# A change to a kernel

A Trainium2 kernel in Tile. Each change is traced through the code before it is run; then its result is given, and at the end why.

## The inputs

The reference program's inputs, by name, type and shape:

~~~text
L0_attn_x: float32 [1, 4096, 256]
L0_attn_Wq: float32 [256, 256]
L0_attn_bq: float32 [256]
L0_attn_Wk: float32 [256, 256]
L0_attn_bk: float32 [256]
L0_attn_Wv: float32 [256, 256]
L0_attn_bv: float32 [256]
L0_attn_Wo: float32 [256, 256]
L0_attn_bo: float32 [256]
L0_attn_dp_w1: float32 [256, 128]
L0_attn_dp_b1: float32 [128]
L0_attn_ln_g: float32 [128]
L0_attn_ln_b: float32 [128]
L0_attn_dp_w2: float32 [128, 1]
L0_attn_dp_b2: float32 [1]
L0_attn_g_w1: float32 [1, 16]
L0_attn_g_b1: float32 [16]
L0_attn_g_w2: float32 [16, 1]
L0_attn_g_b2: float32 [1]
L0_ffn_w_shared_in: float32 [256, 512]
L0_ffn_w_shared_out: float32 [256, 256]
L0_ffn_w1_shared: float32 [256, 512]
L0_ffn_w2: float32 [8, 256, 256]
L0_ffn_w_gate: float32 [256, 8]
L0_ffn_gate_bias: float32 [8]
L0_c: float32 [1, 256]
L0_wmod: float32 [256, 1536]
L1_attn_Wq: float32 [256, 256]
L1_attn_Wk: float32 [256, 256]
L1_attn_Wv: float32 [256, 256]
L1_attn_Wb: float32 [256, 4]
L1_attn_Wgamma: float32 [256, 4]
L1_attn_rot_logit: float32 [4]
L1_attn_conv_q: float32 [256, 4]
L1_attn_conv_k: float32 [256, 4]
L1_attn_conv_v: float32 [256, 4]
L1_attn_o_norm_w: float32 [64]
L1_attn_Wo: float32 [256, 256]
L1_attn_frac_conv_w: float32 [4, 256, 2]
L1_attn_frac_gate_w: float32 [256, 1]
L1_attn_frac_gate_b: float32 [1]
L1_attn_mixer_norm_w: float32 [256]
L1_ffn_weight_q: int8 [256, 256]
L1_ffn_weight_scale: float32 [256]
L1_ffn_bias: float32 [256]
L1_c: float32 [1, 256]
L1_wmod: float32 [256, 1536]
~~~

## The kernel

This version passes the check below. Parts that the changes do not touch are left out, as marked.

~~~python
from contextlib import ExitStack
import concourse.bass as bass
import concourse.tile as tile
from concourse import mybir
from concourse._compat import with_exitstack
F32 = mybir.dt.float32
F32R = mybir.dt.float32r
BF16 = mybir.dt.bfloat16
I8 = mybir.dt.int8
I32 = mybir.dt.int32
AF = mybir.ActivationFunctionType
ALU = mybir.AluOpType
AX = mybir.AxisListType
PSUM = bass.MemoryType.PSUM
P = 128
S = 4096
C = 256
NT = S // P
NB = S // 512
MASKED = -1e30
LN_EPS = 1e-5
# ... lines 22 to 24 left out
ROUND = 12582912.0
# ... lines 26 to 28 left out
K_N = K_RANK + 8
C_QK = 0
C_KQ = C_QK + P
C_N = C_KQ + P
D_INC = 0
# ... lines 34 to 42 stand in the diff
    a, b = i[:, None], i[None, :]
    chunk = (a // 32) == (b // 32)
    k = np.zeros((P, K_N), np.float32)
    k[:, K_ID : K_ID + P] = np.eye(P)
    k[:, K_ONE] = (i % 32) == 16
# ... lines 48 to 53 left out
    delta[:, D_CH : D_CH + 4] = ((i[:, None] // 32) == np.arange(4)[None, :]) / 32.0
# ... lines 55 to 60 left out
    trig = np.concatenate([np.cos(ang), np.sin(ang)], axis=1).astype(f)
    return {"const_k": k, "const_causal": causal, "const_delta": delta, "const_trig": trig}
class _Net:
# ... lines 64 to 66 left out
    def t(self, pool, shape, tag, dt=F32, bufs=None):
        self.n += 1
        more = {} if bufs is None else {"bufs": bufs}
        return pool.tile(shape, dt, tag=tag, name=f"{tag}_{self.n}", **more)
# ... lines 71 to 82 left out
    def power(self, pool, src, n, tag):
        r = self.t(pool, [P, n], tag)
        self.nc.gpsimd.tensor_tensor(r, src, self.mhalf[:, 0:n], ALU.pow)
        return r
    def normed(self, pool, srcs, width, tag):
        nc = self.nc
        st = self.t(pool, [P, 4, 6], tag + "st")
        mv = self.t(pool, [P, 4, 2], tag + "mv")
        for s in range(4):
            nc.vector.bn_stats(st[:, s, :], srcs[s])
            nc.vector.bn_aggr(mv[:, s, :], st[:, s, :])
        ve = self.t(pool, [P, 4], tag + "ve")
        nc.vector.tensor_scalar(ve, mv[:, :, 1], LN_EPS, None, ALU.add)
        rs = self.power(pool, ve, 4, tag + "rs")
        xn = self.t(pool, [P, 4, width], tag + "xn")
        for s in range(4):
            nc.vector.tensor_scalar(
                xn[:, s, :], srcs[s], mv[:, s, 0:1], rs[:, s : s + 1], ALU.subtract, ALU.mult
            )
        return xn
    def transposed(self, psum, tag, src, outs, scale, bias):
        nc = self.nc
        for k in range(2):
# ... lines 106 to 110 left out
            nc.scalar.activation(
                outs[k], ps, AF.Identity, bias=bias[:, k : k + 1], scale=scale[:, k : k + 1]
            )
    def mm(self, out, lhsT, rhs, start=True, skip=False):
        self.tc.keep_in_program_order(
            self.nc.tensor.matmul(out, lhsT, rhs, start=start, stop=True, skip_group_check=skip)
        )
    def setup(self):
# ... lines 119 to 123 left out
        self.identb = self.t(cp, [P, P], "identb", BF16)
        nc.vector.tensor_copy(self.identb, self.ident)
        self.mhalf = self.t(cp, [P, 8], "mhalf")
        nc.vector.memset(self.mhalf, -0.5)
        with self.tc.tile_pool(name="modw", bufs=2) as wp, self.tc.tile_pool(
# ... lines 129 to 142 left out
        ps = self.t(pp, [P, 8], "pc")
# ... lines 144 to 183 left out
    def attention(self):
# ... lines 185 to 188 left out
        for pair in self.kts:
# ... lines 190 to 196 left out
        wp = ap_
        causal = self.t(wp, [P, C_N], "causal", BF16)
        nc.gpsimd.dma_start(out=causal, in_=a["const_causal"])
        self.masks = []
        for at in (C_QK, C_KQ):
# ... lines 202 to 207 left out
        with ExitStack() as c:
# ... lines 209 to 211 left out
            self.small = e(tc.tile_pool(name="asmall", bufs=2))
            self.ps_e = e(tc.tile_pool(name="ps_e", bufs=3, space=PSUM))
            self.ps_m = e(tc.tile_pool(name="ps_m", bufs=2, space=PSUM))
            self.ps_o = e(tc.tile_pool(name="ps_o", bufs=1, space=PSUM))
            self.interleave([(g, T if g % 2 == 0 else NB - 1 - T) for g in range(4) for T in range(NB)])
    def interleave(self, steps):
# ... lines 218 to 240 left out
        for i, (g, T) in enumerate(steps):
# ... lines 242 to 249 left out
            for n in range(halves[i] // 2):
                for half in range(2):
                    made = next(main)
                    at = start[i] + 2 * n + half + 1
# ... lines 254 to 267 left out
    def load_keys(self, g, b=None):
        cols = slice(0, S) if b is None else slice(512 * b, 512 * (b + 1))
        for h in range(4):
            pair, par = divmod(h, 2)
# ... lines 272 to 276 left out
    def load_queries(self, g, T):
        cols = slice(512 * T, 512 * (T + 1))
        qs = [self.t(self.qp, [P, 512], f"q{pair}", F32R) for pair in range(2)]
        for h in range(4):
            pair, par = divmod(h, 2)
# ... lines 282 to 286 left out
    def attn_inputs(self):
# ... lines 288 to 290 left out
        with tc.tile_pool(name="aw", bufs=1) as wp, tc.tile_pool(name="ain", bufs=2) as ip, tc.tile_pool(
            name="aps", bufs=8, space=PSUM
        ) as pp:
# ... lines 294 to 318 left out
            xs = a["L0_attn_x"].rearrange("o (n p) c -> p (o n) c", p=P)
            for b in range(NB):
                x4 = self.t(ip, [P, 4, C], "x4")
                nc.sync.dma_start(out=x4, in_=xs[:, 4 * b : 4 * b + 4, :])
                xn = self.normed(ip, [x4[:, s, :] for s in range(4)], C, "a")
# ... lines 324 to 329 left out
                ):
                    for ch in range(2):
# ... lines 332 to 338 left out
                        half = self.t(ip, [P, 2, 512], "half")
# ... lines 340 to 347 left out
                for s2 in range(2):
                    ps = self.t(pp, [P, 2, C], "ps")
                    for s in range(2):
                        at = (2 * s2 + s) * P
# ... lines 352 to 380 left out
                pg = self.t(pp, [P, 4], "ps")
# ... lines 382 to 392 left out
    def maxima(self, g, T, k):
# ... lines 394 to 396 left out
        def logits(ps, pair, s, at, lo, w, masked=False):
# ... lines 398 to 408 left out
        for pair in range(2):
# ... lines 410 to 421 left out
            for group in ((1, 3), (2,)):
                ps = self.t(self.ps_m, [P, 2, 512], "m")
                at = 0
# ... lines 425 to 427 left out
                at = 0
# ... lines 429 to 440 left out
        nm = self.t(self.small, [P, 4, 4], "nm")
# ... lines 442 to 447 left out
        ps = self.t(self.ps_m, [P, 2, 512], "m")
# ... lines 449 to 452 left out
        for h in range(4):
            pair, par = divmod(h, 2)
# ... lines 455 to 458 left out
    def weighted(self, g, T):
        nc = self.nc
        kts, qs = self.kts[g % 2], self.q.pop((g, T))
        po = self.t(self.ps_o, [P, 512], "o")
# ... lines 463 to 466 left out
        def times_values(n, es):
            at = 0
# ... lines 469 to 484 left out
        for n, unit in enumerate(units):
            masked = n == 4 * T
            width = sum(w for _, _, w in unit)
            es = []
            for pair in range(2):
# ... lines 490 to 493 left out
                at = 0
# ... lines 495 to 509 left out
                yield lambda n=n, es=es: times_values(n, es)
    def divided(self, g, T, ot):
        nc = self.nc
        ps = self.t(self.ps_m, [P, 2, 512], "m")
# ... lines 514 to 526 left out
    def mixture(self):
        nc, tc, a = self.nc, self.tc, self.a
        m = self.mods[0]
        with ExitStack() as c:
# ... lines 531 to 533 left out
            pp = e(tc.tile_pool(name="mp", bufs=8, space=PSUM))
# ... lines 535 to 551 left out
            for b in range(NB):
                x4 = self.x[:, 4 * b : 4 * b + 4, :]
# ... lines 554 to 586 left out
                xn = self.normed(sp, [x4[:, s, :] for s in range(4)], C, "n")
                hT = self.t(sp, [P, 2, 512], "hT")
                self.transposed(pp, "p", xn, [hT[:, k, :] for k in range(2)], m["cb"], m["sb"])
                pg = self.t(pp, [P, 4, 8], "p")
# ... lines 591 to 612 left out
                for n in range(2):
                    best = self.t(sp, [P, 4], f"best{n}")
                    nc.vector.tensor_reduce(best, left, AX.X, ALU.max)
# ... lines 616 to 619 left out
                    nc.vector.tensor_reduce(first, one, AX.X, ALU.max)
                    nc.vector.tensor_tensor(one, one, wide(first), ALU.is_equal)
                    if n == 0:
                        left = self.t(sp, [P, 4, 8], "left")
                        nc.vector.scalar_tensor_tensor(left, one, -2.0, pr, ALU.mult, ALU.add)
                        picked = one
                    else:
                        nc.vector.tensor_tensor(picked, picked, one, ALU.add)
# ... lines 628 to 630 left out
                for i, w in enumerate(w_in):
# ... lines 632 to 647 left out
                for s in range(4):
                    rows = slice(s * P, (s + 1) * P)
# ... lines 650 to 655 left out
                    nc.scalar.copy(acc, ps)
                    for ep in range(4):
# ... lines 658 to 666 left out
                        for e2 in range(2):
                            ei = 2 * ep + e2
                            nc.vector.scalar_tensor_tensor(
                                acc, ps[:, e2, :], wd[:, s, ei : ei + 1], acc, ALU.mult, ALU.add
                            )
                    nc.gpsimd.tensor_tensor(acc, acc, m["gb"], ALU.mult)
                    nc.gpsimd.tensor_tensor(x4[:, s, :], acc, x4[:, s, :], ALU.add)
    def layer1(self):
        nc, tc, a = self.nc, self.tc, self.a
        with ExitStack() as c:
            e = c.enter_context
            self.wp = wp = e(tc.tile_pool(name="lw", bufs=1))
            self.sp = e(tc.tile_pool(name="ls", bufs=2))
            self.kept = e(tc.tile_pool(name="lk", bufs=KEPT))
            self.dp = e(tc.tile_pool(name="ld", bufs=2, space=bass.MemoryType.DRAM))
            self.pf = e(tc.tile_pool(name="lf", bufs=4, space=PSUM))
# ... lines 683 to 685 left out
            self.pT = self.t(wp, [P, 6, 3 + 512], "pT")
            nc.gpsimd.memset(self.hT[:, :, 0:8], 0.0)
            nc.gpsimd.memset(self.pT[:, :, 0:3], 0.0)
            self.U = [self.t(wp, [P, 4, P], f"U{i}") for i in range(6)]
            for u in self.U:
# ... lines 691 to 706 stand in the diff
                    ahead -= 1.0
    def stream(self, parts):
        waiting = []
        def later(n, f, quiet=False):
            waiting.append([n, f, quiet])
        def due(step):
            for w in waiting:
                w[0] -= step
            while any(w[0] <= 0 for w in waiting):
                w = next(w for w in waiting if w[0] <= 0)
                waiting.remove(w)
                w[1]()
                if not w[2]:
                    yield None
        for at in parts(later):
            yield at
            yield from due(1)
        while waiting:
            yield from due(1)
    def layer1_weights(self):
        nc, a, wp = self.nc, self.a, self.wp
        m = self.mods[1]
# ... lines 729 to 731 left out
        w["masks"] = self.t(wp, [P, D_N], "masks")
        nc.sync.dma_start(out=w["masks"], in_=a["const_delta"])
        w["bg"] = self.t(wp, [P, 2, 9], "bg")
        for src, lo, hi in (("Wb", 0, 4), ("Wgamma", 4, 8), ("frac_gate_w", 8, 9)):
            nc.sync.dma_start(
                out=w["bg"][:, :, lo:hi], in_=a["L1_attn_" + src].rearrange("(k p) n -> p k n", p=P)
            )
# ... lines 739 to 744 stand in the diff
        w["conv"] = self.t(wp, [P, 3, 2, 4, P], "conv")
        fw = self.t(wp, [P, 4, 2, 2], "fw")
        nc.sync.dma_start(
            out=fw.rearrange("p i k t -> p (i k) t"),
# ... lines 749 to 751 left out
        nc.vector.tensor_tensor(own, fw[:, 0, :, 1], fw[:, 1, :, 1], ALU.add)
        for i in (2, 3):
            nc.vector.tensor_tensor(own, own, fw[:, i, :, 1], ALU.add)
        nc.vector.tensor_scalar(own, own, 2.0, None, ALU.add)
# ... lines 756 to 770 left out
        w["unmix"] = self.t(wp, [P, 4], "unmix")
        nc.vector.tensor_scalar(w["unmix"], w["mix"], -1.0, 1.0, ALU.mult, ALU.add)
        w["o"] = self.weight(wp, a["L1_attn_Wo"], C, "Wo")
        onw = self.t(wp, [P, 1], "onw")
        for half in range(2):
            nc.sync.dma_start(
                out=onw[64 * half : 64 * half + 64, :],
# ... lines 778 to 782 left out
        w["gmw"] = self.rows(wp, a["L1_attn_mixer_norm_w"], C, "gmw")
        nc.vector.tensor_tensor(w["gmw"], w["gmw"], m["ga"], ALU.mult)
# ... lines 785 to 788 left out
        w["qT"] = self.t(wp, [P, 2, C], "wqT", BF16)
        for k in range(2):
            ps = self.t(self.pf, [P, C], "f", BF16)
            for ok in range(2):
                nc.tensor.transpose(
                    ps[:, ok * P : (ok + 1) * P], wb[:, ok, k * P : (k + 1) * P], self.identb
                )
            nc.vector.tensor_copy(w["qT"][:, k, :], ps)
        w["wsg"] = self.rows(wp, a["L1_ffn_weight_scale"], C, "wsg")
        nc.vector.tensor_tensor(w["wsg"], w["wsg"], m["gb"], ALU.mult)
# ... lines 799 to 852 stand in the diff
        )
    def project(self, b):
        nc, w, m, sp = self.nc, self.w, self.mods[1], self.sp
        xn, hT, pT = self.xn, self.hT, self.pT
        for k in range(2):
            ps = self.t(self.pf, [P, 512], "f")
            for s in range(4):
                self.tp(ps[:, s * P : (s + 1) * P], xn[:, s, k * P : (k + 1) * P], self.ident)
            nc.scalar.activation(
                hT[:, k, 8:520], ps, AF.Identity, bias=m["sa"][:, k : k + 1], scale=m["ca"][:, k : k + 1]
            )
            yield None
        trig = self.t(sp, [P, 4, 64], "trig")
        nc.sync.dma_start(
            out=trig, in_=self.a["const_trig"].rearrange("(n p) f -> p n f", p=P)[:, 4 * b : 4 * b + 4, :]
        )
        pg = self.t(self.pf, [P, 4, 9], "f")
        for s in range(4):
# ... lines 871 to 877 stand in the diff
            for ch in range(2):
                ps = self.t(self.pf, [P, 512], "f")
                for k in range(2):
                    self.mma(ps, w[name][:, k, ch * P : (ch + 1) * P], hT[:, k, 8:520], k, 2)
                    if k == 0:
# ... lines 883 to 907 stand in the diff
            for ch in range(2):
                for t in range(4):
                    self.mma(
                        pqk[:, i, ch * P : (ch + 1) * P],
# ... lines 912 to 916 left out
                if (i, ch) != (1, 1):
                    yield None
        qk = self.t(sp, [P, 2, 4, 64], "qk", bufs=1)
        nc.scalar.activation(qk.rearrange("p i h d -> p (i h d)"), pqk.rearrange("p i c -> p (i c)"), AF.Silu)
        cs = self.t(sp, [P, 2, 4, 32], "cs", bufs=1)
        mix = w["mix"].unsqueeze(2).to_broadcast([P, 4, 32])
# ... lines 923 to 966 stand in the diff
            for t in range(4):
                self.mma(
                    pvf[:, 0, ch * P : (ch + 1) * P],
                    self.pT[:, 4 + ch, s * P + t : s * P + t + P],
# ... lines 971 to 974 left out
            yield None
        for ch in range(2):
            for i in range(5):
                at = 8 + s * P - (0 if i == 0 else 2 ** (i - 1))
                self.mma(
                    pvf[:, 1, ch * P : (ch + 1) * P], self.hT[:, ch, at : at + P], w["frac"][:, ch, i, :], i, 5
# ... lines 981 to 1000 stand in the diff
        qT = self.t(self.kept, [P, 2, P], "qT")
        kT = self.t(self.kept, [P, 2, P], "kT")
        kbT = self.t(self.sp, [P, 2, P], "kbT")
        ps = [self.t(self.pf, [P, 2, 2, P], "f") for _ in range(2)]
        for z, (src, out) in enumerate(
            ((kept["rot"][:, 0], ps[0][:, 0]), (kept["kk"][:, 0], ps[0][:, 1]), (kept["kk"][:, 1], ps[1][:, 0]))
        ):
            for pair in range(2):
                self.tp(
                    out[:, pair, :],
                    src[:, 2 * pair : 2 * pair + 2, :].rearrange("p h d -> p (h d)"),
                    self.ident,
                )
        nc.scalar.copy(qT, ps[0][:, 0])
        nc.scalar.copy(kT, ps[0][:, 1])
        nc.scalar.copy(kbT, ps[1][:, 0])
        kept.update(qT=qT, kT=kT, kbT=kbT)
    def products(self, n, later):
        nc, sp, kept = self.nc, self.sp, self.tiles[n]
        b, t = divmod(n, 4)
        if t == 0:
            self.Ls = self.t(sp, [P, 32, 32], "Ls", bufs=1)
        ps = [self.t(self.pf, [P, 2, P], "f") for _ in range(2)]
        for pair in range(2):
            for par in range(2):
                rows = slice(64 * par, 64 * par + 64)
                self.mm(ps[par][:, pair, :], kept["kbT"][rows, pair, :], kept["kT"][rows, pair, :])
        L = self.t(sp, [P, 4, P], "L", bufs=1)
        for par in range(2):
            nc.scalar.copy(L.rearrange("p (a b) j -> p b a j", b=2)[:, par], ps[par])
        dL = self.t(self.dp, [32, 4, 4, 32], "dL")
        for c in range(4):
            at = slice(32 * c, 32 * c + 32)
            nc.sync.dma_start(out=dL[:, c], in_=L[at, :, at])
        for e in range(2):
            at = 64 * e + 16 * t
            nc.sync.dma_start(out=self.Ls[at : at + 16], in_=dL.rearrange("i c h j -> (c h) i j"))
        if t == 3:
            self.solve(b, later)
    def solve(self, b, later):
# ... lines 1041 to 1062 stand in the diff
                    out=dU.rearrange("t c h (m e) r -> (t c h) m e r", e=2)[:, :, e, :],
                    in_=T[64 * e : 64 * e + 64],
                )
            for t in range(4):
                for c in range(4):
                    at = slice(32 * c, 32 * c + 32)
                    nc.sync.dma_start(
# ... lines 1070 to 1092 stand in the diff
        pu = ps[:, 0:2, :].rearrange("p a (b d) -> p (a b) d", d=64)
        for h in range(4):
            self.mm(pu[:, h, :], U[:, h, :], kept["v"][:, h, :])
        for h in range(4):
            pair, par = divmod(h, 2)
            self.mm(ps[64 * par : 64 * par + 64, 2 + pair, :], kept["kk"][:, 1, h, :], U[:, h, :])
        uw = self.t(self.sp, [P, 4, P], "uw")
        nc.scalar.copy(uw, ps)
        kept["u"] = uw[:, 0:2, :].rearrange("p a (b d) -> p (a b) d", d=64)
        kept["w"] = uw[:, 2:4, :]
    def scan(self, n, later):
        nc, sp, kept = self.nc, self.sp, self.tiles[n]
        u, wT, gm = kept["u"], kept["w"], kept["gm"]
        kept["states"] = []
        kept["ut"] = ut = self.t(sp, [P, 4, 64], "ut")
        for c in range(4):
            rows = slice(32 * c, 32 * c + 32)
            state = self.state
            kept["states"].append(state)
            pw = self.t(self.pw, [P, 2, 512], "w")
            for pair in range(2):
                for par in range(2):
# ... lines 1115 to 1122 stand in the diff
                    pw[rows, :, 0:128].rearrange("p b (a d) -> p a b d", d=64),
                    ALU.subtract,
                )
            )
            b = (n + 1) // 4
            yield b if (c == 2 and n + 1 < NT) else None
            if c == 2 and n + 1 < NT:
                self.from_inverse(n + 1)
                yield None
            for pair in range(2):
                for par in range(2):
                    h = 2 * pair + par
                    self.mm(
                        pw[64 * par : 64 * par + 64, 0, 128 + 64 * pair : 192 + 64 * pair],
                        kept["kk"][rows, 0, h, :],
# ... lines 1138 to 1144 stand in the diff
            )
            yield None
    def weights(self, n):
        nc, kept = self.nc, self.tiles[n]
        ps = [self.t(self.pf, [P, 2, P], "f") for _ in range(2)]
        for pair in range(2):
# ... lines 1151 to 1160 stand in the diff
        for c in range(4):
            rows = slice(32 * c, 32 * c + 32)
            for pair in range(2):
                for par in range(2):
                    half = slice(64 * par, 64 * par + 64)
                    self.tc.keep_in_program_order(
                        nc.tensor.matmul(
                            po[rows, par, 64 * pair : 64 * pair + 64],
                            kept["qT"][half, pair, rows],
                            kept["states"][c][half, pair, :],
                            start=(pair == 0),
                            stop=False,
                            skip_group_check=True,
                        )
                    )
        for h in range(4):
            pair, par = divmod(h, 2)
            self.mm(
                po[:, par, 64 * pair : 64 * pair + 64],
                kept["A"][:, h, :],
                kept["ut"][:, h, :],
# ... lines 1182 to 1203 stand in the diff
        for k in range(2):
            self.tp(ps[:, k, :], kept["o"][:, 2 * k : 2 * k + 2, :].rearrange("p h d -> p (h d)"), self.ident)
        oT = self.t(self.sp, [P, 2, P], "oT")
# ... lines 1207 to 1268 stand in the diff
    net.setup()
    with tc.tile_pool(name="heads", bufs=1) as hp:
        net.o = net.t(hp, [P, NT, C], "o")
        with tc.tile_pool(name="attn", bufs=1) as ap_:
            net.ctx_attn = ap_
# ... lines 1274 to 1279 left out
def kernel(**inputs):
    import numpy as _np
    import concourse.bacc as _bacc
    from concourse.bass_utils import run_bass_kernel_spmd as _run
# ... lines 1284 to 1300 left out
~~~

## The check

Each version is built for the chip and then run in the instruction-level simulator with its race detector on. The run must end, and the outputs must be finite and agree with the reference within bounds. A version can fail by a data race, a semaphore race, a deadlock, NaN or inf, wrong values, a read of memory that it has not written, or a refusal by the build. The simulator fills memory that was never written with NaN and refuses most reads of bytes that still belong to an earlier tile. Tile gives a tile its slot at its first write; tiles of one tag take their slots in the order in which the code first writes them, while other ready work may be reordered; a deadlock over slots is found when the kernel is built.

## Change 1, to the kernel above

~~~diff
--- before.py
+++ after.py
@@ -34,9 +34,9 @@
 D_CH = D_INC + P
 D_EYE = D_CH + 4
 D_N = D_EYE + 16 * 32
-LEAD = 7
+LEAD = 14
 RATE = 14 / 15
-KEPT = 8
+KEPT = 9
 def _constants():
     import numpy as np
     i = np.arange(P)
@@ -691,16 +691,21 @@
                 nc.gpsimd.memset(u, 0.0)
             self.state = self.t(self.sp, [P, 2, 64], "S", bufs=7)
             nc.vector.memset(self.state, 0.0)
-            self.tiles, self.blocks, self.solved, self.behind = {}, {}, 0, None
+            self.tiles, self.blocks, self.solved, self.columns = {}, {}, 0, []; self.count=0
             front, back = self.stream(self.fronts), self.stream(self.backs)
-            while self.solved < 1:
-                next(front)
+            def alone(b):
+                while self.solved < b + 1:
+                    next(front, None)
+                    self.solving()
+            alone(0)
             for _ in range(LEAD):
                 next(front, None)
             ahead = 0.0
+            self.count=0
             for at in back:
-                while at is not None and self.solved < at + 1:
-                    next(front)
+                self.count+=1
+                if at is not None:
+                    alone(at)
                 ahead += RATE
                 while ahead >= 1.0:
                     next(front, None)
@@ -739,6 +744,8 @@
         w["bgb"] = self.t(wp, [P, 9], "bgb")
         nc.vector.memset(w["bgb"], 0.0)
         nc.sync.dma_start(out=w["bgb"][:, 8:9], in_=a["L1_attn_frac_gate_b"].partition_broadcast(P))
+        w["ones"] = self.t(wp, [P, P], "ones")
+        nc.gpsimd.memset(w["ones"], 1.0)
         taps = self.t(wp, [P, 3, 2, 4], "taps")
         for i, name in enumerate(("conv_q", "conv_k", "conv_v")):
             nc.sync.dma_start(out=taps[:, i], in_=a["L1_attn_" + name].rearrange("(k p) t -> p k t", p=P))
@@ -799,54 +806,49 @@
         w["bgo"] = self.rows(wp, a["L1_ffn_bias"], C, "bgo")
         nc.vector.tensor_tensor(w["bgo"], w["bgo"], m["gb"], ALU.mult)
     def fronts(self, later):
-        self.norm_block(0)
+        nc = self.nc
+        for f in self.norm_block(0):
+            f()
         for b in range(NB):
             yield from self.project(b)
             for s in range(4):
-                if s == 3 and b + 1 < NB:
-                    self.norm_block(b + 1)
-                yield from self.convolve(b, s)
+                if s == 2 and b + 1 < NB:
+                    for k, f in enumerate(self.norm_block(b + 1)):
+                        later(4 + 2 * k, f, quiet=True)
+                yield from self.convolve(b, s, later)
                 n = 4 * b + s
-                later(6, lambda n=n: self.by_channel(n))
-                later(8, lambda n=n: self.products(n, later))
-            nc = self.nc
+                later(8, lambda n=n: self.by_channel(n))
+                later(10, lambda n=n: self.products(n, later))
             nc.gpsimd.tensor_copy(self.hT[:, :, 0:8], self.hT[:, :, 512:520])
             nc.gpsimd.tensor_copy(self.pT[:, :, 0:3], self.pT[:, :, 512:515])
-    def statistics(self, x4, tag):
+    def norm_block(self, b):
         nc, sp = self.nc, self.sp
-        st = self.t(sp, [P, 4, 6], tag + "st")
-        mv = self.t(sp, [P, 4, 2], tag + "mv")
-        for s in range(4):
-            nc.vector.bn_stats(st[:, s, :], x4[:, s, :])
-            nc.vector.bn_aggr(mv[:, s, :], st[:, s, :])
-        ve = self.t(sp, [P, 4], tag + "ve")
-        nc.vector.tensor_scalar(ve, mv[:, :, 1], LN_EPS, None, ALU.add)
-        rs = self.power(sp, ve, 4, tag + "rs")
-        nm = self.t(sp, [P, 4], tag + "nm")
-        nc.vector.scalar_tensor_tensor(nm, mv[:, :, 0], -1.0, rs, ALU.mult, ALU.mult)
-        return rs, nm
-    def apply(self, x4, stats, tag):
-        xn = self.t(self.sp, [P, 4, C], tag, bufs=1)
-        rs, nm = stats
-        for s in range(4):
-            self.nc.scalar.activation(
-                xn[:, s, :], x4[:, s, :], AF.Identity, bias=nm[:, s : s + 1], scale=rs[:, s : s + 1]
-            )
-        return xn
-    def norm_block(self, b):
         x4 = self.x[:, 4 * b : 4 * b + 4, :]
-        self.xn = self.apply(x4, self.statistics(x4, "n"), "nxn")
+        st = self.t(sp, [P, 4, 6], "nst")
+        mv = self.t(sp, [P, 4, 2], "nmv")
+        rs = self.t(sp, [P, 4], "nrs")
+        nm = self.t(sp, [P, 4], "nnm")
+        def statistics(ss):
+            for s in ss:
+                self.dv(nc.vector.bn_stats(st[:, s, :], x4[:, s, :]))
+            for s in ss:
+                self.dv(nc.vector.bn_aggr(mv[:, s, :], st[:, s, :]))
+        def roots():
+            ve = self.t(sp, [P, 4], "nve")
+            self.dv(nc.vector.tensor_scalar(ve, mv[:, :, 1], LN_EPS, None, ALU.add))
+            nc.gpsimd.tensor_tensor(rs, ve, self.mhalf[:, 0:4], ALU.pow)
+        def apply():
+            self.dv(nc.vector.scalar_tensor_tensor(nm, mv[:, :, 0], -1.0, rs, ALU.mult, ALU.mult))
+            self.xn = xn = self.t(sp, [P, 4, C], "nxn", bufs=1)
+            for s in range(4):
+                nc.scalar.activation(
+                    xn[:, s, :], x4[:, s, :], AF.Identity, bias=nm[:, s : s + 1], scale=rs[:, s : s + 1]
+                )
+        return [lambda: statistics((0, 1)), lambda: statistics((2, 3)), roots, apply]
     def tp(self, out, src, ident):
         self.tc.keep_in_program_order(self.nc.tensor.transpose(out, src, ident))
-    def inturn(self, ins):
-        if self.behind is not None:
-            self.tc.add_manual_dep(
-                ins.ins,
-                self.behind.ins.name,
-                mybir.DependencyInfo(mybir.DependencyClass.NoSync, mybir.DependencyReason.DATA),
-                reason="inturn",
-            )
-        self.behind = ins
+    def dv(self, ins):
+        self.tc.keep_in_program_order(ins)
     def mma(self, out, lhsT, rhs, k, n):
         self.tc.keep_in_program_order(
             self.nc.tensor.matmul(out, lhsT, rhs, start=(k == 0), stop=(k == n - 1))
@@ -871,7 +873,7 @@
             for k in range(2):
                 self.mma(pg[:, s, :], hT[:, k, 8 + s * P : 8 + (s + 1) * P], w["bg"][:, k, :], k, 2)
         bg = self.t(sp, [P, 4, 9], "bgs")
-        nc.vector.tensor_tensor(bg, pg, w["bgb"].unsqueeze(1).to_broadcast([P, 4, 9]), ALU.add)
+        self.dv(nc.vector.tensor_tensor(bg, pg, w["bgb"].unsqueeze(1).to_broadcast([P, 4, 9]), ALU.add))
         nc.scalar.activation(bg, bg, AF.Sigmoid)
         yield None
         for i, name in enumerate(("q", "k", "v")):
@@ -883,25 +885,27 @@
                         yield None
                 nc.scalar.copy(pT[:, 2 * i + ch, 3:515], ps)
                 yield None
-        pgm = self.t(self.pf, [P, 4, 2, 4], "f")
+        gc = self.t(sp, [P, 4, 4, 4], "gc", bufs=1)
         for s in range(4):
-            gb = self.t(sp, [P, 4, 64], "gb", bufs=1)
-            nc.gpsimd.tensor_copy(gb, bg[:, s, 4:8].unsqueeze(2).to_broadcast([P, 4, 64]))
-            for pair in range(2):
-                self.mm(
-                    pgm[:, s, pair, :],
-                    gb[:, 2 * pair : 2 * pair + 2, :].rearrange("p h d -> p (h d)"),
-                    w["masks"][:, D_CH : D_CH + 4],
-                )
+            nc.gpsimd.tensor_tensor(
+                gc[:, s],
+                bg[:, s, 4:8].unsqueeze(2).to_broadcast([P, 4, 4]),
+                w["masks"][:, D_CH : D_CH + 4].unsqueeze(1).to_broadcast([P, 4, 4]),
+                ALU.mult,
+            )
+        pgm = self.t(self.pf, [P, 4, 2, 2, 4], "f")
+        self.mm(pgm.rearrange("p s a b c -> p (s a b c)"), w["ones"], gc.rearrange("p s h c -> p (s h c)"))
         gm = self.t(sp, [P, 4, 2, 4], "gm", bufs=3)
-        nc.vector.tensor_copy(gm, pgm)
+        for par in range(2):
+            half = slice(64 * par, 64 * par + 64)
+            nc.scalar.copy(gm[half], pgm[half, :, :, par, :])
         self.blocks[b] = {"bg": bg, "gm": gm, "trig": trig}
         yield None
-    def convolve(self, b, s):
+    def convolve(self, b, s, later):
         nc, w, sp = self.nc, self.w, self.sp
         blk = self.blocks[b]
         bg = blk["bg"][:, s, :]
-        kept = {}
+        kept = {"gm": blk["gm"][:, s]}
         self.tiles[4 * b + s] = kept
         pqk = self.t(self.pf, [P, 2, C], "f")
         for i in range(2):
@@ -923,44 +927,51 @@
         for z in range(2):
             turn = blk["trig"][:, s, 32 * z : 32 * z + 32].unsqueeze(1).to_broadcast([P, 4, 32])
             nc.gpsimd.tensor_tensor(cs[:, z], turn, mix, ALU.mult)
-        by = [self.t(sp, [P, 8, 32, 2], f"by{z}", bufs=1) for z in range(2)]
-        for z in range(2):
-            nc.vector.tensor_tensor(
-                by[z].rearrange("p (i h) f two -> p i (h f) two", i=2),
-                qk.rearrange("p i h (f two) -> p i (h f) two", two=2),
-                cs[:, z]
-                .rearrange("p h f -> p (h f)")
-                .unsqueeze(1)
-                .unsqueeze(3)
-                .to_broadcast([P, 2, 4 * 32, 2]),
-                ALU.mult,
-            )
-        turned = self.t(sp, [P, 8, 64], "turned", bufs=1)
-        nc.vector.tensor_tensor(turned[:, :, 0:32], by[0][:, :, :, 0], by[1][:, :, :, 1], ALU.subtract)
-        nc.vector.tensor_tensor(turned[:, :, 32:64], by[1][:, :, :, 0], by[0][:, :, :, 1], ALU.add)
         rot = self.t(sp, [P, 2, 4, 64], "rot")
         for h in range(4):
-            nc.vector.scalar_tensor_tensor(
-                rot[:, :, h, :],
-                qk[:, :, h, :],
-                w["unmix"][:, h : h + 1],
-                turned.rearrange("p (i h) d -> p i h d", i=2)[:, :, h, :],
-                ALU.mult,
-                ALU.add,
-            )
-        sq = self.t(sp, [P, 8, 64], "sq", bufs=1)
-        nc.scalar.activation(sq, rot.rearrange("p i h d -> p (i h) d"), AF.Square)
-        ss = self.t(sp, [P, 8], "ss")
-        nc.vector.tensor_reduce(ss, sq, AX.X, ALU.add)
-        nc.vector.tensor_scalar(ss, ss, 1e-6, None, ALU.add)
-        eps = self.t(self.kept, [P, 4], "eps")
-        nc.vector.tensor_scalar(eps, ss[:, 0:4], LN_EPS, None, ALU.mult)
-        rk = self.power(sp, ss[:, 4:8], 4, "rk")
-        kk = self.t(self.kept, [P, 2, 4, 64], "kk")
-        nc.vector.tensor_tensor(kk[:, 0], rot[:, 1], rk.unsqueeze(2).to_broadcast([P, 4, 64]), ALU.mult)
-        beta = bg[:, 0:4].unsqueeze(2).to_broadcast([P, 4, 64])
-        nc.gpsimd.tensor_tensor(kk[:, 1], kk[:, 0], beta, ALU.mult)
-        kept.update(eps=eps, kk=kk, rot=rot, gm=blk["gm"][:, s])
+            nc.scalar.activation(rot[:, :, h, :], qk[:, :, h, :], AF.Identity, scale=w["unmix"][:, h : h + 1])
+        by = [self.t(sp, [P, 8, 32, 2], f"by{z}", bufs=1) for z in range(2)]
+        rot8 = rot.rearrange("p i h d -> p (i h) d")
+        kept["rot"] = rot
+        def turning():
+            for z in range(2):
+                self.dv(
+                    nc.vector.tensor_tensor(
+                        by[z].rearrange("p (i h) f two -> p i (h f) two", i=2),
+                        qk.rearrange("p i h (f two) -> p i (h f) two", two=2),
+                        cs[:, z]
+                        .rearrange("p h f -> p (h f)")
+                        .unsqueeze(1)
+                        .unsqueeze(3)
+                        .to_broadcast([P, 2, 4 * 32, 2]),
+                        ALU.mult,
+                    )
+                )
+        def turned():
+            t = self.t(sp, [P, 8, 64], "turned", bufs=1)
+            self.dv(
+                nc.vector.tensor_tensor(t[:, :, 0:32], by[0][:, :, :, 0], by[1][:, :, :, 1], ALU.subtract)
+            )
+            self.dv(nc.vector.tensor_tensor(t[:, :, 32:64], by[1][:, :, :, 0], by[0][:, :, :, 1], ALU.add))
+            self.dv(nc.vector.tensor_tensor(rot8, rot8, t, ALU.add))
+            kept["sq"] = t
+            nc.scalar.activation(t, rot8, AF.Square)
+        def lengths():
+            ss = self.t(sp, [P, 8], "ss")
+            self.dv(nc.vector.tensor_reduce(ss, kept.pop("sq"), AX.X, ALU.add))
+            nc.gpsimd.tensor_scalar(ss, ss, 1e-6, None, ALU.add)
+            rk = self.power(sp, ss[:, 4:8], 4, "rk")
+            rb = self.t(sp, [P, 4], "rb")
+            nc.gpsimd.tensor_tensor(rb, rk, bg[:, 0:4], ALU.mult)
+            kept["eps"] = eps = self.t(self.kept, [P, 4], "eps")
+            nc.gpsimd.tensor_scalar(eps, ss[:, 0:4], LN_EPS, None, ALU.mult)
+            kept["kk"] = kk = self.t(self.kept, [P, 2, 4, 64], "kk")
+            for z, scale in enumerate((rk, rb)):
+                for h in range(4):
+                    nc.scalar.activation(kk[:, z, h, :], rot[:, 1, h, :], AF.Identity, scale=scale[:, h : h + 1])
+        later(1, turning, quiet=True)
+        later(2, turned, quiet=True)
+        later(4, lengths, quiet=True)
         yield None
         pvf = self.t(self.pf, [P, 2, C], "f")
         for ch in range(2):
@@ -981,20 +992,22 @@
                 )
             if ch == 0:
                 yield None
-        v = self.t(self.kept, [P, 4, 64], "v")
+        kept["v"] = v = self.t(self.kept, [P, 4, 64], "v")
         nc.scalar.activation(v.rearrange("p h d -> p (h d)"), pvf[:, 0, :], AF.Silu)
+        for h in range(4):
+            nc.scalar.activation(v[:, h, :], v[:, h, :], AF.Identity, scale=bg[:, h : h + 1])
         junk = self.t(sp, [P, C], "junk", bufs=1)
         ssq = self.t(sp, [P, 1], "ssq")
         nc.scalar.activation(junk, pvf[:, 1, :], AF.Square, accum_out=ssq)
-        nc.vector.tensor_scalar(ssq, ssq, 1.0 / C, LN_EPS, ALU.mult, ALU.add)
+        nc.gpsimd.tensor_scalar(ssq, ssq, 1.0 / C, LN_EPS, ALU.mult, ALU.add)
         rg = self.power(sp, ssq, 1, "rg")
-        nc.vector.tensor_tensor(rg, rg, bg[:, 8:9], ALU.mult)
-        mixer = self.t(sp, [P, C], "mixer", bufs=1)
-        nc.vector.scalar_tensor_tensor(mixer, pvf[:, 1, :], rg, w["gmw"], ALU.mult, ALU.mult)
-        x = self.x[:, 4 * b + s, :]
-        nc.gpsimd.tensor_tensor(x, mixer, x, ALU.add)
-        nc.gpsimd.tensor_tensor(v, v, beta, ALU.mult)
-        kept["v"] = v
+        nc.gpsimd.tensor_tensor(rg, rg, bg[:, 8:9], ALU.mult)
+        def mixed():
+            mixer = self.t(sp, [P, C], "mixer", bufs=1)
+            self.dv(nc.vector.scalar_tensor_tensor(mixer, pvf[:, 1, :], rg, w["gmw"], ALU.mult, ALU.mult))
+            x = self.x[:, 4 * b + s, :]
+            nc.gpsimd.tensor_tensor(x, mixer, x, ALU.add)
+        later(3, mixed, quiet=True)
         yield None
     def by_channel(self, n):
         nc, kept = self.nc, self.tiles[n]
@@ -1041,22 +1054,21 @@
         nc, sp, w, Ls = self.nc, self.sp, self.w, self.Ls
         T = self.t(sp, [P, 16, 32], "T", bufs=1)
         nc.scalar.copy(T.rearrange("p m r -> p (m r)"), w["masks"][:, D_EYE:])
-        def columns(js):
-            for j in js:
-                m, n = j // 2 + 1, 31 - j
-                step = self.t(sp, [P, 16, 32], "step", bufs=1)
-                below = T[:, 0:m, j + 1 : 32]
-                self.inturn(
-                    nc.vector.tensor_tensor(
-                        step[:, 0:m, 0:n],
-                        T[:, 0:m, j].unsqueeze(2).to_broadcast([P, m, n]),
-                        Ls[:, j + 1 : 32, j].unsqueeze(1).to_broadcast([P, m, n]),
-                        ALU.mult,
-                    )
-                )
-                self.inturn(nc.vector.tensor_tensor(below, below, step[:, 0:m, 0:n], ALU.subtract))
+        def column(j):
+            m, n = j // 2 + 1, 31 - j
+            step = self.t(sp, [P, 16, 32], "step", bufs=1)
+            below = T[:, 0:m, j + 1 : 32]
+            self.dv(
+                nc.vector.tensor_tensor(
+                    step[:, 0:m, 0:n],
+                    T[:, 0:m, j].unsqueeze(2).to_broadcast([P, m, n]),
+                    Ls[:, j + 1 : 32, j].unsqueeze(1).to_broadcast([P, m, n]),
+                    ALU.mult,
+                )
+            )
+            self.dv(nc.vector.tensor_tensor(below, below, step[:, 0:m, 0:n], ALU.subtract))
         def last():
-            columns([30])
+            column(30)
             dU = self.t(self.dp, [4, 4, 4, 32, 32], "dU")
             for e in range(2):
                 nc.sync.dma_start(
@@ -1070,23 +1082,38 @@
                         out=self.U[(4 * b + t) % 6][at, :, at], in_=dU[t, c].rearrange("h j r -> j h r")
                     )
             self.solved += 1
-        for k in range(15):
-            later(9 + k, lambda k=k: columns((2 * k, 2 * k + 1)), quiet=True)
-        later(24, last, quiet=True)
+            self.at=self.count
+        def begin():
+            self.columns = [lambda j=j: column(j) for j in range(30)] + [last]
+        later(8, begin, quiet=True)
+    def solving(self, n=2):
+        for f in self.columns[:n]:
+            f()
+        self.columns = self.columns[n:]
     def backs(self, later):
         for n in range(NT):
             if n == 0:
                 self.from_inverse(0)
                 yield 0
             yield from self.scan(n, later)
-            later(1, lambda n=n: self.weights(n))
-            later(3, lambda n=n: self.outputs(n))
-            later(6, lambda n=n: self.outputs_by_channel(n))
-            later(8, lambda n=n: self.projected(n))
-            if n % 4 == 3:
-                for k, f in enumerate(self.quantised(n // 4)):
-                    later(10 + 2 * k, f, quiet=(k == 0))
+            for at, f, quiet in (
+                (1, self.weights, False),
+                (2, self.masked, True),
+                (3, self.outputs, False),
+                (4, self.squares, True),
+                (6, self.normed_outputs, True),
+                (7, self.outputs_by_channel, False),
+                (9, self.projected, False),
+                (10, self.added, True),
+                (12, self.moved, True),
+                (13, self.rounded, True),
+                (15, self.rounded_by_channel, False),
+                (17, self.multiplied, False),
+                (18, self.stored, True),
+            ):
+                later(at, lambda f=f, n=n: f(n), quiet=quiet)
     def from_inverse(self, n):
+        print('back',n,'front',max(self.tiles),'solved',self.solved,'live',len(self.tiles),'since',self.count-getattr(self,'at',0))
         nc, kept = self.nc, self.tiles[n]
         U = self.U[n % 6]
         ps = self.t(self.pf, [P, 4, P], "f")
@@ -1115,8 +1142,12 @@
                     half = slice(64 * par, 64 * par + 64)
                     self.mm(pw[rows, par, 64 * pair : 64 * pair + 64], wT[half, pair, rows], state[half, pair, :])
             gs = self.t(sp, [P, 2, 64], "gs")
-            nc.vector.tensor_tensor(gs, state, gm[:, :, c].unsqueeze(2).to_broadcast([P, 2, 64]), ALU.mult)
-            self.inturn(
+            for pair in range(2):
+                nc.scalar.activation(
+                    gs[:, pair, :], state[:, pair, :], AF.Identity, scale=gm[:, pair, c : c + 1]
+                )
+            self.solving(3)
+            self.dv(
                 nc.vector.tensor_tensor(
                     ut[rows].rearrange("p (a b) d -> p a b d", b=2),
                     u[rows].rearrange("p (a b) d -> p a b d", b=2),
@@ -1138,7 +1169,8 @@
                         ut[rows, h, :],
                     )
             self.state = self.t(sp, [P, 2, 64], "S", bufs=7)
-            self.inturn(
+            self.solving()
+            self.dv(
                 nc.vector.tensor_tensor(
                     self.state, gs, pw[:, 0, 128:256].rearrange("p (a d) -> p a d", d=64), ALU.add
                 )
@@ -1151,10 +1183,15 @@
             for par in range(2):
                 rows = slice(64 * par, 64 * par + 64)
                 self.mm(ps[par][:, pair, :], kept["kT"][rows, pair, :], kept["qT"][rows, pair, :])
+        kept["pA"] = ps
+    def masked(self, n):
+        nc, kept = self.nc, self.tiles[n]
         kept["A"] = A = self.t(self.sp, [P, 4, P], "A")
         mask = self.w["masks"][:, D_INC : D_INC + P].unsqueeze(1).to_broadcast([P, 2, P])
-        for par in range(2):
-            nc.vector.tensor_tensor(A.rearrange("p (a b) i -> p b a i", b=2)[:, par], ps[par], mask, ALU.mult)
+        for par, ps in enumerate(kept.pop("pA")):
+            self.dv(
+                nc.vector.tensor_tensor(A.rearrange("p (a b) i -> p b a i", b=2)[:, par], ps, mask, ALU.mult)
+            )
     def outputs(self, n):
         nc, sp, kept = self.nc, self.sp, self.tiles[n]
         po = self.t(self.pw, [P, 2, 512], "o")
@@ -1182,22 +1219,33 @@
                 start=False,
                 skip=True,
             )
-        osq = self.t(sp, [P, 2, P], "osq", bufs=1)
+        kept["osq"] = osq = self.t(sp, [P, 2, P], "osq", bufs=1)
         nc.scalar.activation(osq, po[:, :, 0:128], AF.Square)
+        kept["po"] = po
+    def squares(self, n):
+        nc, sp, kept = self.nc, self.sp, self.tiles[n]
         os_ = self.t(sp, [P, 4], "os")
-        nc.vector.tensor_reduce(
-            os_.rearrange("p (a b) -> p b a", b=2), osq.rearrange("p b (a d) -> p b a d", d=64), AX.X, ALU.add
+        self.dv(
+            nc.vector.tensor_reduce(
+                os_.rearrange("p (a b) -> p b a", b=2),
+                kept.pop("osq").rearrange("p b (a d) -> p b a d", d=64),
+                AX.X,
+                ALU.add,
+            )
         )
-        nc.vector.scalar_tensor_tensor(os_, os_, 1.0 / 64, kept["eps"], ALU.mult, ALU.add)
-        ro = self.power(sp, os_, 4, "ro")
-        o = self.t(sp, [P, 4, 64], "on")
-        nc.vector.tensor_tensor(
-            o.rearrange("p (a b) d -> p b a d", b=2),
-            po[:, :, 0:128].rearrange("p b (a d) -> p b a d", d=64),
-            ro.rearrange("p (a b) -> p b a", b=2).unsqueeze(3).to_broadcast([P, 2, 2, 64]),
-            ALU.mult,
+        self.dv(nc.vector.scalar_tensor_tensor(os_, os_, 1.0 / 64, kept["eps"], ALU.mult, ALU.add))
+        kept["ro"] = self.power(sp, os_, 4, "ro")
+    def normed_outputs(self, n):
+        nc, kept = self.nc, self.tiles[n]
+        kept["o"] = o = self.t(self.sp, [P, 4, 64], "on")
+        self.dv(
+            nc.vector.tensor_tensor(
+                o.rearrange("p (a b) d -> p b a d", b=2),
+                kept.pop("po")[:, :, 0:128].rearrange("p b (a d) -> p b a d", d=64),
+                kept.pop("ro").rearrange("p (a b) -> p b a", b=2).unsqueeze(3).to_broadcast([P, 2, 2, 64]),
+                ALU.mult,
+            )
         )
-        kept["o"] = o
     def outputs_by_channel(self, n):
         nc, kept = self.nc, self.tiles[n]
         ps = self.t(self.pf, [P, 2, P], "f")
@@ -1207,62 +1255,63 @@
         nc.scalar.copy(oT, ps)
         kept["oT"] = oT
     def projected(self, n):
-        kept = self.tiles.pop(n)
-        ps = self.t(self.pf, [P, C], "f")
+        kept = self.tiles[n]
+        kept["px"] = ps = self.t(self.pf, [P, C], "f")
         for k in range(2):
             self.mma(ps, kept["oT"][:, k, :], self.w["o"][:, k, :], k, 2)
+    def added(self, n):
+        nc, sp, kept = self.nc, self.sp, self.tiles[n]
         x = self.x[:, n, :]
-        self.nc.vector.tensor_tensor(x, ps, x, ALU.add)
-    def quantised(self, b):
-        nc, w, sp, m = self.nc, self.w, self.sp, self.mods[1]
-        x4 = self.x[:, 4 * b : 4 * b + 4, :]
-        kept = {}
-        def rounded():
-            y = self.apply(x4, self.statistics(x4, "y"), "yxn")
-            nc.vector.tensor_tensor(y, y, m["cbr"].unsqueeze(1).to_broadcast([P, 4, C]), ALU.mult)
-            nc.vector.tensor_tensor(y, y, m["sbr"].unsqueeze(1).to_broadcast([P, 4, C]), ALU.add)
-            am = self.t(sp, [P, 4], "am")
-            nc.vector.tensor_reduce(am, y, AX.X, ALU.max, apply_absolute_value=True)
-            kept["xs"] = xs = self.t(sp, [P, 4], "xs")
-            nc.vector.tensor_scalar(xs, am, 1e-6, 1.0 / 127.0, ALU.max, ALU.mult)
-            rs = self.t(sp, [P, 4], "rs")
-            nc.vector.reciprocal(rs, xs)
-            kept["xq"] = xq = self.t(sp, [P, 4, C], "xq", BF16, bufs=1)
-            for s in range(4):
-                nc.vector.tensor_scalar(y[:, s, :], y[:, s, :], rs[:, s : s + 1], -128.0, ALU.mult, ALU.max)
-            nc.vector.tensor_scalar(y, y, 127.0, ROUND, ALU.min, ALU.add)
-            nc.vector.tensor_scalar(xq, y, ROUND, None, ALU.subtract)
-            kept["xT"] = self.t(sp, [P, 2, 512], "xT", BF16, bufs=1)
-            nc.gpsimd.tensor_tensor(x4, x4, w["bgo"].unsqueeze(1).to_broadcast([P, 4, C]), ALU.add)
-        def turned(k):
-            ps = self.t(self.pf, [P, 512], "f", BF16)
-            for s in range(4):
-                self.tp(ps[:, s * P : (s + 1) * P], kept["xq"][:, s, k * P : (k + 1) * P], self.identb)
-            nc.scalar.copy(kept["xT"][:, k, :], ps)
-        def multiplied(half):
-            ps = self.t(self.pf, [P, 2, C], "f")
-            for s2 in range(2):
-                s = 2 * half + s2
-                for k in range(2):
-                    self.mma(ps[:, s2, :], kept["xT"][:, k, s * P : (s + 1) * P], w["qT"][:, k, :], k, 2)
-            for s2 in range(2):
-                s = 2 * half + s2
-                z = self.t(sp, [P, C], "z", bufs=1)
-                nc.vector.scalar_tensor_tensor(
-                    z, ps[:, s2, :], kept["xs"][:, s : s + 1], w["wsg"], ALU.mult, ALU.mult
-                )
-                nc.gpsimd.tensor_tensor(x4[:, s, :], x4[:, s, :], z, ALU.add)
-            if half:
-                nc.sync.dma_start(
-                    out=self.out.rearrange("o (n p) c -> p (o n) c", p=P)[:, 4 * b : 4 * b + 4, :], in_=x4
-                )
-        return [
-            rounded,
-            lambda: turned(0),
-            lambda: turned(1),
-            lambda: multiplied(0),
-            lambda: multiplied(1),
-        ]
+        self.dv(nc.vector.tensor_tensor(x, kept.pop("px"), x, ALU.add))
+        st = self.t(sp, [P, 6], "yst")
+        kept["mv"] = mv = self.t(sp, [P, 2], "ymv")
+        self.dv(nc.vector.bn_stats(st, x))
+        self.dv(nc.vector.bn_aggr(mv, st))
+        ve = self.t(sp, [P, 1], "yve")
+        nc.gpsimd.tensor_scalar(ve, mv[:, 1:2], LN_EPS, None, ALU.add)
+        kept["rs"] = self.power(sp, ve, 1, "yrs")
+    def moved(self, n):
+        nc, sp, kept, m = self.nc, self.sp, self.tiles[n], self.mods[1]
+        x = self.x[:, n, :]
+        kept["y"] = y = self.t(sp, [P, C], "y")
+        mean = kept.pop("mv")[:, 0:1]
+        self.dv(nc.vector.scalar_tensor_tensor(y, x, mean, m["cbr"], ALU.subtract, ALU.mult))
+        self.dv(nc.vector.scalar_tensor_tensor(y, y, kept.pop("rs"), m["sbr"], ALU.mult, ALU.add))
+        nc.gpsimd.tensor_tensor(x, x, self.w["bgo"], ALU.add)
+        am = self.t(sp, [P, 1], "am")
+        self.dv(nc.vector.tensor_reduce(am, y, AX.X, ALU.max, apply_absolute_value=True))
+        kept["xs"] = xs = self.t(sp, [P, 1], "xs", bufs=3)
+        self.dv(nc.vector.tensor_scalar(xs, am, 1e-6, 1.0 / 127.0, ALU.max, ALU.mult))
+    def rounded(self, n):
+        nc, sp, kept = self.nc, self.sp, self.tiles[n]
+        y = kept.pop("y")
+        rq = self.t(sp, [P, 1], "rq")
+        self.dv(nc.vector.reciprocal(rq, kept["xs"]))
+        self.dv(nc.vector.tensor_scalar(y, y, rq, -128.0, ALU.mult, ALU.max))
+        self.dv(nc.vector.tensor_scalar(y, y, 127.0, ROUND, ALU.min, ALU.add))
+        kept["xq"] = xq = self.t(sp, [P, C], "xq", BF16)
+        self.dv(nc.vector.tensor_scalar(xq, y, ROUND, None, ALU.subtract))
+    def rounded_by_channel(self, n):
+        nc, kept = self.nc, self.tiles[n]
+        ps = self.t(self.pf, [P, 2, P], "f", BF16)
+        for k in range(2):
+            self.tp(ps[:, k, :], kept["xq"][:, k * P : (k + 1) * P], self.identb)
+        kept["xT"] = xT = self.t(self.sp, [P, 2, P], "xT", BF16)
+        nc.scalar.copy(xT, ps)
+    def multiplied(self, n):
+        kept = self.tiles[n]
+        kept["pz"] = ps = self.t(self.pf, [P, C], "f")
+        for k in range(2):
+            self.mma(ps, kept["xT"][:, k, :], self.w["qT"][:, k, :], k, 2)
+    def stored(self, n):
+        nc, kept = self.nc, self.tiles.pop(n)
+        x = self.x[:, n, :]
+        z = self.t(self.sp, [P, C], "z")
+        self.dv(
+            nc.vector.scalar_tensor_tensor(z, kept["pz"], kept["xs"], self.w["wsg"], ALU.mult, ALU.mult)
+        )
+        nc.gpsimd.tensor_tensor(x, x, z, ALU.add)
+        nc.sync.dma_start(out=self.out.rearrange("o (n p) c -> n p (o c)", p=P)[n], in_=x)
 @with_exitstack
 def two_layers(ctx: ExitStack, tc: tile.TileContext, a: dict, out: bass.AP):
     net = _Net(ctx, tc, a, out)
~~~

### Trace

1. The diff in order.
- Constants: `LEAD` 7 to 14, `KEPT` 8 to 9.
- `layer1`: `alone`, `self.columns`, `self.count`.
- Weights: a new `ones` tile.
- `fronts`: `norm_block` split into four deferred parts, `by_channel` at 8, `products` at 10.
- `inturn` replaced by `dv`, which calls `keep_in_program_order` on most layer 1 VectorE work.
- `project`: `gc` and one matmul into `pgm`.
- `convolve`: `turning`, `turned`, `lengths` and `mixed` deferred.
- `solve`: single columns, driven by `solving`.
- `backs`: thirteen deferred parts per tile, so `ps`, `po`, `px` and `pz` are read one or more steps after they are written.
- Quantisation per tile: tags `y`, `xs`, `xq`, `xT`, `z`.
- A `print`.

2. Does `gc` give the old `gm`? `gc[:, s]` is gamma times the `D_CH` columns, which hold 1/32 inside a chunk. The all-ones stationary operand sums over 128 partitions, giving the chunk mean in every output row. Head h = 2·pair + par, and `gm[half]` takes `par` on partitions 64·par. Output width is 4·2·2·4 = 64 fp32, or 256 bytes, inside one bank. `ones` is filled by `memset` in the weights part, before `project`. The values hold.

3. Is the other arithmetic the same? `v` times `bg[:, h]` equals the old beta product. `kk[:, 1]` scaled by `rb` = rk·beta is the old value. `rot` is first qk·unmix and then adds `t`. `moved` computes (x − mean)·cbr, then ·rs + sbr, equal to the old form. `bgo` is added to x after `y` has read it. These close.

4. Which engines read PSUM? `gm` is copied by ScalarE. `masked`, `mixed`, `added` and `stored` use VectorE, each with one PSUM tensor input. The new GpSimd operations take `bg`, `ss`, `ssq`, `ve`, `x`, `z` and other tiles, all SBUF. The Trainium skill (PSUM — Partial Sum Buffer) forbids GpSimd in PSUM; no new line does that.

5. Is `xn` ready? `norm_block(b + 1)` is registered at s == 2 with delays 4, 6, 8, 10. Convolve has about 8 steps and two convolves remain, so `apply` at 10 precedes `project(b + 1)` at 16. For b = 0 the four functions run at once. Closed.

6. Are columns lost when `begin` replaces the list? A block of front work is 16 + 32 steps. The back calls `solving(3)` and `solving(2)` four times per tile, 20 columns, so 31 entries take about 1.6 tiles. The next `begin` is four tiles away. `alone` drains any remainder. At n = 0 no column is pending after `alone(0)`. Closed.

7. Are U slots overwritten early? `last` for block 1 writes U[4], U[5], U[0], U[1]. It is traced around n = 3, after `from_inverse(1)`. Closed.

8. State tiles: `outputs(n)` runs at step 3 of the next scan. Alive are four saved states, the starting one and one new one, six of seven. `uw`, `ut`, `A`, `osq`, `y` and `xs` each live less than their slot count in tiles. `rot(n)` is last read by `by_channel(n)` at the end of convolve n + 1, before `rot(n + 2)`. Closed.

9. The kept pool: the front sits near tile 10 when `from_inverse(4)` is traced at n = 3. `kk` 3 to 10 is 8 live, with 9 slots. The margin is one tile.

10. The PSUM pool `lf` has 4 slots for tag "f". Slots come from whichever tile is released, so the live count matters. `pvf` is written from step 5 of a convolve. `mixed`, registered before the last yield with delay 3, reads it in the due pass of step 10. `pqk` of the next tile is first written at step 9 and its Silu is traced after its last matmul, at step 12.

11. Also at step 10, `products` of the previous tile in the block is due. It stands earlier in `waiting` than `mixed` and is not quiet, so it runs first and yields. Live then: `pvf`, `pqk` and the two `ps` of `products`, exactly 4 of 4. `by_channel` at step 8 needs `pvf` + 2 = 3.

12. What does the back hold across a front step? `weights` leaves two `ps` for `masked`; `projected` leaves `px` for `added`; `multiplied` leaves `pz` for `stored`. Each producer is non-quiet, so a yield and up to two front steps stand between it and its reader. In the old code the readers followed in the same function.

13. If `products` falls just after `projected`: `pvf`, `pqk`, `px` hold 3, and two more are needed. The second `ps` matmul waits. `pqk` is released only by Silu, which needs PE matmuls later in the kept order. `pvf` needs `mixed` and `px` needs `added`, both on VectorE.

14. Can VectorE reach them? Before `added` the scan part runs, for instance `self.mm(pw[...])` followed by `self.dv(...)` on `ut` or the state. That `dv` needs a matmul behind the blocked one, and `added` and `mixed` stand behind that `dv`. This is a cycle over slots. If instead `products` falls in the second front step, directly before `added`, no dependent `dv` intervenes and it clears.

15. How often does this meet? The back has 9 + 6 = 15 yields per tile and the front averages 14, so phase repeats per block, with three convolve-to-convolve joins. Three of the 15 back yields are dangerous for each join at which `products` is due, since `weights`, `projected` and `multiplied` each open one. With `weights` the two `ps` raise the demand to 6. The exact phase is not traced here, so the hit is likely but not proven.

16. Weighing: values, engines and SBUF tags close. The new risk is the four "f" slots under a total VectorE order, with the tight kept pool behind it. Any such cycle would be found at the build. The forecast is a deadlock over slots, with a pass possible if the phase misses every window.

Verdict before the run: it deadlocks (chance of passing: 48 in 100).

### Result

The version deadlocked.

~~~text
DeadlockException: Deadlock detected!
Tile cs_7694_25962 (needed by I-25963, InstTensorTensor from kernel.py::929) is waiting for a slot of tag 'cs' of pool 'ls' (bufs=1); all of that tag's slots are held by cs_7565_25441.
Tile trig_8252_28239 (needed by I-28240, InstDMACopy from kernel.py::868) is waiting for a slot of tag 'trig' of pool 'ls' (bufs=2); all of that tag's slots are held by trig_7618_25668, trig_7934_26949.
Tile T_7974_27106 (needed by I-27107, InstTensorCopy from kernel.py::1056) is waiting for a slot of tag 'T' of pool 'ls' (bufs=1); all of that tag's slots are held by T_7657_25822.
Tile f_7550_25382 (needed by I-25384, InstMatmult from kernel.py::116) is waiting for a slot of tag 'f' of pool 'lf' (bufs=4); all of that tag's slots are held by f_7517_25242, f_7545_25359, f_7548_25378, f_7549_25381.
If the tiles on a line above must be live at the same time, raise bufs= for their tag or give some of them another tag.
  line 1346, in kernel: with tile.TileContext(nc) as tc:
~~~

## Trying a fix

Steps 12 to 14 found it: I-25384, an `mm`, needs a fifth "f". f_7549 is its pair's first tile; f_7517, f_7545 and f_7548 are likely `pvf`, `pqk` and `px` or `pz`. ScalarE must empty every deferred tile before the next yield.

~~~diff
--- before.py
+++ after.py
@@ -1003,7 +1003,8 @@
         rg = self.power(sp, ssq, 1, "rg")
         nc.gpsimd.tensor_tensor(rg, rg, bg[:, 8:9], ALU.mult)
+        mixer = self.t(sp, [P, C], "mixer", bufs=1)
+        nc.scalar.copy(mixer, pvf[:, 1, :])
         def mixed():
-            mixer = self.t(sp, [P, C], "mixer", bufs=1)
-            self.dv(nc.vector.scalar_tensor_tensor(mixer, pvf[:, 1, :], rg, w["gmw"], ALU.mult, ALU.mult))
+            self.dv(nc.vector.scalar_tensor_tensor(mixer, mixer, rg, w["gmw"], ALU.mult, ALU.mult))
             x = self.x[:, 4 * b + s, :]
             nc.gpsimd.tensor_tensor(x, mixer, x, ALU.add)
@@ -1184,13 +1185,13 @@
                 rows = slice(64 * par, 64 * par + 64)
                 self.mm(ps[par][:, pair, :], kept["kT"][rows, pair, :], kept["qT"][rows, pair, :])
-        kept["pA"] = ps
+        kept["A"] = A = self.t(self.sp, [P, 4, P], "A")
+        for par in range(2):
+            nc.scalar.copy(A.rearrange("p (a b) i -> p b a i", b=2)[:, par], ps[par])
     def masked(self, n):
         nc, kept = self.nc, self.tiles[n]
-        kept["A"] = A = self.t(self.sp, [P, 4, P], "A")
         mask = self.w["masks"][:, D_INC : D_INC + P].unsqueeze(1).to_broadcast([P, 2, P])
-        for par, ps in enumerate(kept.pop("pA")):
-            self.dv(
-                nc.vector.tensor_tensor(A.rearrange("p (a b) i -> p b a i", b=2)[:, par], ps, mask, ALU.mult)
-            )
+        for par in range(2):
+            A = kept["A"].rearrange("p (a b) i -> p b a i", b=2)[:, par]
+            self.dv(nc.vector.tensor_tensor(A, A, mask, ALU.mult))
     def outputs(self, n):
         nc, sp, kept = self.nc, self.sp, self.tiles[n]
@@ -1257,7 +1258,9 @@
     def projected(self, n):
         kept = self.tiles[n]
-        kept["px"] = ps = self.t(self.pf, [P, C], "f")
+        ps = self.t(self.pf, [P, C], "f")
         for k in range(2):
             self.mma(ps, kept["oT"][:, k, :], self.w["o"][:, k, :], k, 2)
+        kept["px"] = px = self.t(self.sp, [P, C], "z")
+        self.nc.scalar.copy(px, ps)
     def added(self, n):
         nc, sp, kept = self.nc, self.sp, self.tiles[n]
@@ -1301,13 +1304,15 @@
     def multiplied(self, n):
         kept = self.tiles[n]
-        kept["pz"] = ps = self.t(self.pf, [P, C], "f")
+        ps = self.t(self.pf, [P, C], "f")
         for k in range(2):
             self.mma(ps, kept["xT"][:, k, :], self.w["qT"][:, k, :], k, 2)
+        kept["pz"] = z = self.t(self.sp, [P, C], "z")
+        self.nc.scalar.copy(z, ps)
     def stored(self, n):
         nc, kept = self.nc, self.tiles.pop(n)
         x = self.x[:, n, :]
-        z = self.t(self.sp, [P, C], "z")
+        z = kept["pz"]
         self.dv(
-            nc.vector.scalar_tensor_tensor(z, kept["pz"], kept["xs"], self.w["wsg"], ALU.mult, ALU.mult)
+            nc.vector.scalar_tensor_tensor(z, z, kept["xs"], self.w["wsg"], ALU.mult, ALU.mult)
         )
         nc.gpsimd.tensor_tensor(x, x, z, ALU.add)
~~~

Only the front's current tile now spans a yield, so "f" needs at most three of four slots. The copies reuse `mixer`, `A` and two "z" slots, adding no SBUF bytes. `eps` reaches about nine live tiles of nine, and `Ls` can wait for the last columns, which do not depend on it. Space and such second faults remain the risk; a pass is likelier than not. Chance of passing: 77 in 100.

The patched version passed the check.

The run confirms that the patch cures the fault for the check; it was not run on a chip. "ScalarE must empty every deferred tile" is too strong: a VectorE read inside the producing part, as before the change, would also release the slot. The patch gives up the deferred reads of "f" tiles for five ScalarE copies per tile; `po`, from the pool `pw`, is still read later, by `normed_outputs`. It holds `mixer`, `A` and the "z" tiles longer. No hunk was tested alone.

## Why change 1 failed

The code and the message give the rule: a slot is free only after its tile's last use, so when matmuls are kept in program order and one waits for a slot of a full tag, at least one of the tag's tiles must reach its last use without the waiting matmul or any queued after it. Here the deferred VectorE reads stood behind a `dv` that needs such a matmul, and the other holders still needed such matmuls themselves. Before the change, the functions making `px`, the `ps` pair of `weights` and `pvf` also issued their VectorE reads, without a yield after the last matmul.

On a chip. The build stops while the instructions are being ordered, so no program exists and nothing reaches a chip.

The trace in hindsight. Steps 10 to 14 decide the case, and their account of the slots and the two kept orders holds.

Step 15 left the phase open, and the result settles it: the phase does meet a window. The forecast of a deadlock was right, though given at close to even odds.

Step 9 counts `kk`, yet `eps` in the same pool lives longer, since `squares(n)` reads it four steps into the next scan. Its margin is therefore narrower than the one tile stated. The patched version passed with `KEPT` still 9, so this pool stopped nothing.

To carry over. When PSUM readers are deferred past other stages while matmuls and VectorE work are both kept in program order, count the live tiles of the tag at each interleaving, and where the tag is full, ask whether every held slot's release stands behind the matmul that waits or one queued after it; one release that does not, and that nothing else holds up, is enough to clear the wait.
